# First full version of a four-phase hybrid block (decayed latent attention, gated channel mix, rotary causal attention, gated channel mix) with hand-placed semaphores on five engines

A Trainium2 kernel in raw Bass, reviewed for correctness before it was run.

## The reference

~~~python
import numpy as np
import jax
import jax.numpy as jnp
def _softmax(x, axis=-1):
    return jax.nn.softmax(x, axis=axis)
def _gelu(x):
    return jax.nn.gelu(x, approximate=True)
def _silu(x):
    return jax.nn.silu(x)
def _sigmoid(x):
    return jax.nn.sigmoid(x)
def _layernorm(x, axis=-1, eps=1e-05):
    m = jnp.mean(x, axis=axis, keepdims=True)
    v = jnp.var(x, axis=axis, keepdims=True)
    return (x - m) / jnp.sqrt(v + eps)
def _scatter_add(tgt, idx, src, axis=0):
    return tgt.at[idx].add(src)
def _segment_sum(src, seg, n):
    return jax.ops.segment_sum(src, seg, n)
kernel_name = 'mk_hybrid_d1_jaxref_r8_16ada8'
def setup_inputs(seed: int=0):
    np.random.seed(seed)
    _w = jnp.asarray
    def _L0_attn_a_setup():
        import jax, jax.numpy as jnp
        import numpy as np
        D_MODEL = 128
        N_HEADS = 16
        HEAD_DIM = D_MODEL // N_HEADS
        D_LATENT = 32
        LAMBDA_DECAY = 0.01
        TIME_STEP = 0.01
        CLAMP = 10000.0
        def _reference_tuple_inner(x, Wq, Wk, Wv, Wo, W_down_kv, W_up_k, W_up_v):
            B, S, _ = x.shape
            q = x @ Wq
            k = x @ Wk
            v = x @ Wv
            latent_kv = (k + v) @ W_down_kv
            k_rec = latent_kv @ W_up_k
            v_rec = latent_kv @ W_up_v
            def heads(t):
                return t.reshape(B, S, N_HEADS, HEAD_DIM).transpose(0, 2, 1, 3)
            qh, kh, vh = (heads(q), heads(k_rec), heads(v_rec))
            scale = 1.0 / (jnp.sqrt(jnp.float32(D_MODEL)) + 1e-08)
            scores = jnp.einsum('bhqd,bhkd->bhqk', qh, kh) * scale
            scores = jnp.clip(jnp.nan_to_num(scores, nan=-1000000000.0), -CLAMP, CLAMP)
            idx = jnp.arange(S, dtype=jnp.float32)
            decay = jnp.exp(-LAMBDA_DECAY * TIME_STEP * jnp.abs(idx[:, None] - idx[None, :]))
            scores = scores * decay[None, None, :, :]
            scores = jnp.clip(jnp.nan_to_num(scores, nan=-1000000000.0), -CLAMP, CLAMP)
            attn = jax.nn.softmax(scores, axis=-1)
            out = jnp.einsum('bhqk,bhkd->bhqd', attn, vh)
            out = out.transpose(0, 2, 1, 3).reshape(B, S, D_MODEL)
            return (out @ Wo, latent_kv)
        key = jax.random.key(seed)
        ks = jax.random.split(key, 8)
        B, S = (2, 256)
        def w(k, i, o):
            return jax.random.normal(k, (i, o), dtype=jnp.float32) * 0.02
        return {'x': jax.random.normal(ks[0], (B, S, D_MODEL), dtype=jnp.float32), 'Wq': w(ks[1], D_MODEL, D_MODEL), 'Wk': w(ks[2], D_MODEL, D_MODEL), 'Wv': w(ks[3], D_MODEL, D_MODEL), 'Wo': w(ks[4], D_MODEL, D_MODEL), 'W_down_kv': w(ks[5], D_MODEL, D_LATENT), 'W_up_k': w(ks[6], D_LATENT, D_MODEL), 'W_up_v': w(ks[7], D_LATENT, D_MODEL)}
    _L0_attn_a_in = _L0_attn_a_setup()
    def _L0_attn_b_setup():
        import jax, jax.numpy as jnp
        import numpy as np
        B, S, D = (2, 256, 128)
        H = 16
        HD = D // H
        THETA = 1000.0
        SCALE = 0.02
        def _rope(t, cos, sin):
            even = t[..., ::2]
            odd = t[..., 1::2]
            return jnp.concatenate([even * cos - odd * sin, odd * cos + even * sin], axis=-1)
        key = jax.random.key(seed)
        k0, k1, k2, k3, k4 = jax.random.split(key, 5)
        x = jax.random.normal(k0, (B, S, D), dtype=jnp.float32)
        wq = SCALE * jax.random.normal(k1, (D, D), dtype=jnp.float32)
        wk = SCALE * jax.random.normal(k2, (D, HD), dtype=jnp.float32)
        wv = SCALE * jax.random.normal(k3, (D, HD), dtype=jnp.float32)
        wo = SCALE * jax.random.normal(k4, (D, D), dtype=jnp.float32)
        return {'x': x, 'wq': wq, 'wk': wk, 'wv': wv, 'wo': wo}
    _L0_attn_b_in = _L0_attn_b_setup()
    def _L0_ffn_setup():
        import jax, jax.numpy as jnp
        import numpy as np
        DIM = 128
        def _reference_tuple_inner(x, W_r, W_k, W_v, mu_r, mu_k):
            B, T, C = x.shape
            x_prev = jnp.concatenate([jnp.zeros((B, 1, C), x.dtype), x[:, :-1, :]], axis=1)
            xr = mu_r * x + (1.0 - mu_r) * x_prev
            xk = mu_k * x + (1.0 - mu_k) * x_prev
            r = jax.nn.sigmoid(jnp.einsum('btc,dc->btd', xr, W_r))
            k = jnp.einsum('btc,dc->btd', xk, W_k)
            k_act = jnp.square(jax.nn.relu(k))
            out = r * jnp.einsum('btc,dc->btd', k_act, W_v)
            new_state = x[:, -1, :]
            return (out, new_state)
        key = jax.random.key(seed)
        ks = jax.random.split(key, 6)
        B, T, C = (8, 256, DIM)
        x = jax.random.normal(ks[0], (B, T, C), dtype=jnp.float32)
        s = 1.0 / np.sqrt(C)
        W_r = jax.random.uniform(ks[1], (C, C), jnp.float32, -s, s)
        W_k = jax.random.uniform(ks[2], (C, C), jnp.float32, -s, s)
        W_v = jax.random.uniform(ks[3], (C, C), jnp.float32, -s, s)
        mu_r = jax.random.uniform(ks[4], (C,), jnp.float32)
        mu_k = jax.random.uniform(ks[5], (C,), jnp.float32)
        return {'x': x, 'W_r': W_r, 'W_k': W_k, 'W_v': W_v, 'mu_r': mu_r, 'mu_k': mu_k}
    _L0_ffn_in = _L0_ffn_setup()
    _d = {'L0_attn_a_x': _L0_attn_a_in['x'], 'L0_attn_a_Wq': _L0_attn_a_in['Wq'], 'L0_attn_a_Wk': _L0_attn_a_in['Wk'], 'L0_attn_a_Wv': _L0_attn_a_in['Wv'], 'L0_attn_a_Wo': _L0_attn_a_in['Wo'], 'L0_attn_a_W_down_kv': _L0_attn_a_in['W_down_kv'], 'L0_attn_a_W_up_k': _L0_attn_a_in['W_up_k'], 'L0_attn_a_W_up_v': _L0_attn_a_in['W_up_v'], 'L0_attn_b_wq': _L0_attn_b_in['wq'], 'L0_attn_b_wk': _L0_attn_b_in['wk'], 'L0_attn_b_wv': _L0_attn_b_in['wv'], 'L0_attn_b_wo': _L0_attn_b_in['wo'], 'L0_ffn_W_r': _L0_ffn_in['W_r'], 'L0_ffn_W_k': _L0_ffn_in['W_k'], 'L0_ffn_W_v': _L0_ffn_in['W_v'], 'L0_ffn_mu_r': _L0_ffn_in['mu_r'], 'L0_ffn_mu_k': _L0_ffn_in['mu_k']}
    _x0 = _d['L0_attn_a_x']
    _d['L0_attn_a_x'] = jax.random.normal(jax.random.fold_in(jax.random.key(seed), 1), (8, 512, 128), dtype=_x0.dtype)
    del _x0
    return _d
def reference(L0_attn_a_x, L0_attn_a_Wq, L0_attn_a_Wk, L0_attn_a_Wv, L0_attn_a_Wo, L0_attn_a_W_down_kv, L0_attn_a_W_up_k, L0_attn_a_W_up_v, L0_attn_b_wq, L0_attn_b_wk, L0_attn_b_wv, L0_attn_b_wo, L0_ffn_W_r, L0_ffn_W_k, L0_ffn_W_v, L0_ffn_mu_r, L0_ffn_mu_k):
    def _L0_attn_a_ref(x, Wq, Wk, Wv, Wo, W_down_kv, W_up_k, W_up_v):
        import jax, jax.numpy as jnp
        import numpy as np
        D_MODEL = 128
        N_HEADS = 16
        HEAD_DIM = D_MODEL // N_HEADS
        D_LATENT = 32
        LAMBDA_DECAY = 0.01
        TIME_STEP = 0.01
        CLAMP = 10000.0
        def _reference_tuple_inner(x, Wq, Wk, Wv, Wo, W_down_kv, W_up_k, W_up_v):
            B, S, _ = x.shape
            q = x @ Wq
            k = x @ Wk
            v = x @ Wv
            latent_kv = (k + v) @ W_down_kv
            k_rec = latent_kv @ W_up_k
            v_rec = latent_kv @ W_up_v
            def heads(t):
                return t.reshape(B, S, N_HEADS, HEAD_DIM).transpose(0, 2, 1, 3)
            qh, kh, vh = (heads(q), heads(k_rec), heads(v_rec))
            scale = 1.0 / (jnp.sqrt(jnp.float32(D_MODEL)) + 1e-08)
            scores = jnp.einsum('bhqd,bhkd->bhqk', qh, kh) * scale
            scores = jnp.clip(jnp.nan_to_num(scores, nan=-1000000000.0), -CLAMP, CLAMP)
            idx = jnp.arange(S, dtype=jnp.float32)
            decay = jnp.exp(-LAMBDA_DECAY * TIME_STEP * jnp.abs(idx[:, None] - idx[None, :]))
            scores = scores * decay[None, None, :, :]
            scores = jnp.clip(jnp.nan_to_num(scores, nan=-1000000000.0), -CLAMP, CLAMP)
            attn = jax.nn.softmax(scores, axis=-1)
            out = jnp.einsum('bhqk,bhkd->bhqd', attn, vh)
            out = out.transpose(0, 2, 1, 3).reshape(B, S, D_MODEL)
            return (out @ Wo, latent_kv)
        return _reference_tuple_inner(x, Wq, Wk, Wv, Wo, W_down_kv, W_up_k, W_up_v)[0]
    def _L0_attn_b_ref(x, wq, wk, wv, wo):
        import jax, jax.numpy as jnp
        import numpy as np
        B, S, D = (2, 256, 128)
        H = 16
        HD = D // H
        THETA = 1000.0
        SCALE = 0.02
        def _rope(t, cos, sin):
            even = t[..., ::2]
            odd = t[..., 1::2]
            return jnp.concatenate([even * cos - odd * sin, odd * cos + even * sin], axis=-1)
        b, s, d = x.shape
        freqs = 1.0 / THETA ** (jnp.arange(0, HD, 2, dtype=jnp.float32) / HD)
        ang = jnp.arange(s, dtype=jnp.float32)[:, None] * freqs[None, :]
        cos, sin = (jnp.cos(ang), jnp.sin(ang))
        q = (x @ wq.T).reshape(b, s, H, HD).transpose(0, 2, 1, 3)
        k = x @ wk
        v = x @ wv
        q = _rope(q, cos[None, None], sin[None, None])
        k = _rope(k, cos[None], sin[None])
        scores = jnp.einsum('bhqd,bkd->bhqk', q, k) / np.float32(np.sqrt(HD))
        causal = jnp.triu(jnp.ones((s, s), dtype=bool), 1)
        scores = jnp.where(causal[None, None], -jnp.inf, scores)
        w = jax.nn.softmax(scores, axis=-1)
        out = jnp.einsum('bhqk,bkd->bhqd', w, v)
        out = out.transpose(0, 2, 1, 3).reshape(b, s, d)
        return out @ wo.T
    def _L0_ffn_ref(x, W_r, W_k, W_v, mu_r, mu_k):
        import jax, jax.numpy as jnp
        import numpy as np
        DIM = 128
        def _reference_tuple_inner(x, W_r, W_k, W_v, mu_r, mu_k):
            B, T, C = x.shape
            x_prev = jnp.concatenate([jnp.zeros((B, 1, C), x.dtype), x[:, :-1, :]], axis=1)
            xr = mu_r * x + (1.0 - mu_r) * x_prev
            xk = mu_k * x + (1.0 - mu_k) * x_prev
            r = jax.nn.sigmoid(jnp.einsum('btc,dc->btd', xr, W_r))
            k = jnp.einsum('btc,dc->btd', xk, W_k)
            k_act = jnp.square(jax.nn.relu(k))
            out = r * jnp.einsum('btc,dc->btd', k_act, W_v)
            new_state = x[:, -1, :]
            return (out, new_state)
        return _reference_tuple_inner(x, W_r, W_k, W_v, mu_r, mu_k)[0]
    x = L0_attn_a_x
    x = x + _L0_attn_a_ref(_layernorm(x, axis=-1), L0_attn_a_Wq, L0_attn_a_Wk, L0_attn_a_Wv, L0_attn_a_Wo, L0_attn_a_W_down_kv, L0_attn_a_W_up_k, L0_attn_a_W_up_v)
    x = x + _L0_ffn_ref(_layernorm(x, axis=-1), L0_ffn_W_r, L0_ffn_W_k, L0_ffn_W_v, L0_ffn_mu_r, L0_ffn_mu_k)
    x = x + _L0_attn_b_ref(_layernorm(x, axis=-1), L0_attn_b_wq, L0_attn_b_wk, L0_attn_b_wv, L0_attn_b_wo)
    x = x + _L0_ffn_ref(_layernorm(x, axis=-1), L0_ffn_W_r, L0_ffn_W_k, L0_ffn_W_v, L0_ffn_mu_r, L0_ffn_mu_k)
    return x
_drawn_inputs = setup_inputs
def setup_inputs(seed=0):
    import zlib
    import numpy as np
    out = dict(_drawn_inputs(seed))
    spreads = {}
    factors = {'L0_attn_a_Wq': 8.0,
     'L0_attn_a_Wk': 8.0,
     'L0_attn_a_Wv': 8.0,
     'L0_attn_a_Wo': 8.0,
     'L0_attn_a_W_down_kv': 8.0,
     'L0_attn_a_W_up_k': 8.0,
     'L0_attn_a_W_up_v': 8.0,
     'L0_attn_b_wq': 8.0,
     'L0_attn_b_wk': 8.0,
     'L0_attn_b_wv': 8.0,
     'L0_attn_b_wo': 8.0,
     'L0_ffn_mu_r': 12.088}
    for name, (base, spread) in spreads.items():
        noise = np.random.default_rng([zlib.crc32(name.encode()), seed]).standard_normal(out[name].shape)
        drawn = base * np.exp(spread * noise) if base else spread * noise
        out[name] = jnp.asarray(drawn.astype(out[name].dtype))
    for name, factor in factors.items():
        out[name] = (out[name] * factor).astype(out[name].dtype)
    return out
~~~

## The kernel

A first version; none has passed the check yet.

The kernel keeps the whole residual `X` in SBUF and runs four phases over eight batch items in hardware loops, storing the result once at the end. The latent key and value projections are folded into `w_kk` and `w_vv` up front, rotary embedding is done with column-swapped weight copies, and heads are selected by masking the query channels. The vector engine does normalisation statistics, masking and evacuation, the Pool engine computes the reciprocal standard deviation with `pow`, the scalar engine does Exp and Tanh, and the tensor engine does all projections and transposes. Each hand-over has its own counting semaphore, with wait values computed from the loop indices.

~~~python
import numpy as np
import concourse.bass as bass
import concourse.mybir as mybir
from contextlib import ExitStack
F32 = mybir.dt.float32
ALU = mybir.AluOpType
ACT = mybir.ActivationFunctionType
AX = mybir.AxisListType
P = 128
B, S = 8, 512
TILES = S // P
H, HD = 16, 8
LAT = 32
CLAMP = 10000.0
EPS = 1e-5
SCALE_A = float(np.float32(1.0) / (np.sqrt(np.float32(P)) + np.float32(1e-8)))
SCALE_B = float(np.float32(1.0) / np.float32(np.sqrt(HD)))
WEIGHTS = ["wq_a", "wk_a", "wv_a", "wo_a", "w_down", "w_up_k", "w_up_v", "wq_b", "wq_b_swapped",
           "wk_b", "wk_b_swapped", "wv_b", "wo_b", "w_r", "w_k", "w_v", "mu_r", "mu_k"]
TABLES = ["identity", "head_mask", "decay", "causal", "rope_cos", "rope_sin"]
def build(nc, dram, out):
    with ExitStack() as ctx:
        def sb(name, shape, dt=F32):
            return ctx.enter_context(nc.sbuf_tensor(name, shape, dt))
        def bank(name):
            return ctx.enter_context(nc.psum_tensor(name, [P, 512], F32))
        def sem(name):
            return ctx.enter_context(nc.semaphore(name))
        X = sb("residual", [P, B, TILES, P])
        w = {n: sb(n + "_sb", list(dram[n].shape)) for n in WEIGHTS + TABLES}
        w_sum = sb("w_sum", [P, P])
        w_sum_t = sb("w_sum_t", [P, P])
        w_lat_t = sb("w_lat_t", [LAT, P])
        w_kk = sb("w_kk", [P, P])
        w_vv = sb("w_vv", [P, P])
        mu_rest = sb("mu_rest", [P, 2])
        half = sb("minus_half", [P, TILES])
        stats = sb("stats", [P, TILES, 6])
        moments = sb("moments", [P, TILES, 2])
        var_eps = sb("var_eps", [P, TILES])
        rstd = sb("rstd", [P, TILES])
        normed = sb("normed", [P, TILES, P])
        xt = sb("xt", [P, 1 + S])
        q_t = sb("q_t", [P, S])
        k_t = sb("k_t", [P, S])
        rot = sb("rot", [P, S])
        v_sb = sb("v_sb", [P, TILES, P])
        q_head = sb("q_head", [P, S])
        w1 = sb("w1", [P, S])
        w2 = sb("w2", [P, S])
        row_max = sb("row_max", [P, 1])
        neg_max = sb("neg_max", [P, 1])
        probs = sb("probs", [P, S])
        probs_t = sb("probs_t", [P, TILES, P])
        row_sum = sb("row_sum", [P, 1])
        row_inv = sb("row_inv", [P, 1])
        o_sb = sb("o_sb", [P, TILES, P])
        o_t = sb("o_t", [P, S])
        mix_r = sb("mix_r", [P, S])
        mix_k = sb("mix_k", [P, S])
        part_r = sb("part_r", [P, S])
        part_k = sb("part_k", [P, S])
        relu_k = sb("relu_k", [P, S])
        act_k = sb("act_k", [P, S])
        gate = sb("gate", [P, S])
        gated = sb("gated", [P, S])
        ps_t, ps_q, ps_k, ps_v, ps_q2, ps_k2, ps_s, ps_o = [
            bank("ps_" + n) for n in ("t", "q", "k", "v", "q2", "k2", "s", "o")]
        loaded = sem("loaded")
        x_loaded = sem("x_loaded")
        names = ("const_ready w_summed w_sum_tr w_sum_copied lat_done lat_copied kv_folded kv_copied "
                 "stats_done moments_done var_done rstd_done normed_done xt_done xt_copied "
                 "proj_done rot_step proj_copied head_picked scores_done w_step weighted max_done "
                 "exp_done pt_done pt_copied sum_step o_done o_scaled ot_done ot_copied wo_done "
                 "x_done mix_step mixed k_done relu_done k_acted ffn_done gate_done gated_done stored")
        s = {n: sem(n) for n in names.split()}
        block = ctx.enter_context(nc.Block())
        N_LOADS = len(WEIGHTS) + len(TABLES)
        PHASES = ["a", "ffn", "b", "ffn"]
        ATT = {0: 0, 2: 1}
        FFN = {1: 0, 3: 1}
        @block.sync
        def _(sp):
            for t in WEIGHTS + TABLES:
                sp.dma_start(w[t][:], dram[t]).then_inc(loaded, 16)
            sp.dma_start(X[:], dram["x"].rearrange("b (t p) d -> p b t d", p=P)).then_inc(x_loaded, 16)
            sp.wait_ge(s["x_done"], 4 * B)
            sp.dma_start(out.rearrange("b (t p) d -> p b t d", p=P), X[:]).then_inc(s["stored"], 16)
            sp.wait_ge(s["stored"], 16)
        @block.gpsimd
        def _(pool):
            pool.memset(half[:], -0.5).then_inc(s["const_ready"], 1)
            pool.wait_ge(s["const_ready"], 3)
            for phase in range(4):
                with pool.Fori(0, B) as b:
                    n = b + (phase * B + 1)
                    pool.wait_ge(s["moments_done"], n)
                    pool.tensor_scalar(var_eps[:], moments[:, :, 1], EPS, None, ALU.add).then_inc(s["var_done"], 1)
                    pool.wait_ge(s["var_done"], n)
                    pool.tensor_tensor(rstd[:], var_eps[:], half[:], ALU.pow).then_inc(s["rstd_done"], 1)
        @block.scalar
        def _(act):
            for phase in range(4):
                with act.Fori(0, B) as b:
                    if phase in ATT:
                        with act.Fori(0, H) as h:
                            for qt in range(TILES):
                                m = ((ATT[phase] * B + b) * H + h) * TILES + (qt + 1)
                                act.wait_ge(s["max_done"], m)
                                act.activation(probs[:], w2[:], ACT.Exp, bias=neg_max[:]).then_inc(s["exp_done"], 1)
                    else:
                        act.wait_ge(s["ffn_done"], b + (FFN[phase] * B + 1))
                        act.activation(gate[:], ps_q[:], ACT.Tanh, scale=0.5).then_inc(s["gate_done"], 1)
        @block.tensor
        def _(pe):
            ident = w["identity"]
            pe.wait_ge(loaded, 16 * N_LOADS)
            pe.wait_ge(s["w_summed"], 1)
            pe.transpose(ps_t[:, 0:P], w_sum[:], ident[:]).then_inc(s["w_sum_tr"], 1)
            pe.wait_ge(s["w_sum_copied"], 1)
            pe.matmul(ps_q[0:LAT, 0:P], w["w_down"][:], w_sum_t[:], start=True, stop=True).then_inc(s["lat_done"], 1)
            pe.wait_ge(s["lat_copied"], 1)
            pe.matmul(ps_k[:, 0:P], w_lat_t[:], w["w_up_k"][:], start=True, stop=True)
            pe.matmul(ps_v[:, 0:P], w_lat_t[:], w["w_up_v"][:], start=True, stop=True).then_inc(s["kv_folded"], 1)
            pe.wait_ge(s["kv_copied"], 1)
            def transposed(n):
                pe.wait_ge(s["normed_done"], n)
                for t in range(TILES):
                    last = pe.transpose(ps_t[:, t * P:(t + 1) * P], normed[:, t, :], ident[:])
                last.then_inc(s["xt_done"], 1)
            for phase in range(4):
                with pe.Fori(0, B) as b:
                    n = b + (phase * B + 1)
                    transposed(n)
                    if phase in ATT:
                        a = ATT[phase]
                        na = b + (a * B + 1)
                        pe.wait_ge(s["xt_copied"], n)
                        xs = xt[:, 1:1 + S]
                        wq, wk = (w["wq_a"], w_kk) if a == 0 else (w["wq_b"], w["wk_b"])
                        wv, nv = (w_vv, P) if a == 0 else (w["wv_b"], HD)
                        pe.matmul(ps_q[:], wq[:], xs, start=True, stop=True)
                        pe.matmul(ps_k[:], wk[:], xs, start=True, stop=True)
                        if a:
                            pe.matmul(ps_q2[:], w["wq_b_swapped"][:], xs, start=True, stop=True)
                            pe.matmul(ps_k2[:], w["wk_b_swapped"][:], xs, start=True, stop=True)
                        for t in range(TILES):
                            last = pe.matmul(ps_v[:, t * P:t * P + nv], xt[:, 1 + t * P:1 + (t + 1) * P], wv[:],
                                             start=True, stop=True)
                        last.then_inc(s["proj_done"], 1)
                        pe.wait_ge(s["proj_copied"], na)
                        with pe.Fori(0, H) as h:
                            pe.wait_ge(s["head_picked"], (a * B + b) * H + h + 1)
                            for qt in range(TILES):
                                m = ((a * B + b) * H + h) * TILES + (qt + 1)
                                pe.matmul(ps_s[:], q_head[:, qt * P:(qt + 1) * P], k_t[:], start=True, stop=True)\
                                  .then_inc(s["scores_done"], 1)
                                pe.wait_ge(s["exp_done"], m)
                                for t in range(TILES):
                                    last = pe.transpose(ps_t[:, t * P:(t + 1) * P], probs[:, t * P:(t + 1) * P], ident[:])
                                last.then_inc(s["pt_done"], 1)
                                pe.wait_ge(s["pt_copied"], m)
                                for t in range(TILES):
                                    v = v_sb[:, t, bass.ds(h * HD, HD)] if a == 0 else v_sb[:, t, 0:HD]
                                    last = pe.matmul(ps_o[:, 0:HD], probs_t[:, t, :], v,
                                                     start=(t == 0), stop=(t == TILES - 1))
                                last.then_inc(s["o_done"], 1)
                                pe.wait_ge(s["o_scaled"], m)
                        for t in range(TILES):
                            last = pe.transpose(ps_t[:, t * P:(t + 1) * P], o_sb[:, t, :], ident[:])
                        last.then_inc(s["ot_done"], 1)
                        pe.wait_ge(s["ot_copied"], na)
                        wo = w["wo_a"] if a == 0 else w["wo_b"]
                        for t in range(TILES):
                            last = pe.matmul(ps_v[:, t * P:(t + 1) * P], o_t[:, t * P:(t + 1) * P], wo[:],
                                             start=True, stop=True)
                        last.then_inc(s["wo_done"], 1)
                    else:
                        nf = b + (FFN[phase] * B + 1)
                        pe.wait_ge(s["mixed"], nf)
                        pe.matmul(ps_k[:], w["w_k"][:], mix_k[:], start=True, stop=True).then_inc(s["k_done"], 1)
                        for t in range(TILES):
                            pe.matmul(ps_q[:, t * P:(t + 1) * P], mix_r[:, t * P:(t + 1) * P], w["w_r"][:],
                                      start=True, stop=True)
                        pe.wait_ge(s["k_acted"], nf)
                        for t in range(TILES):
                            last = pe.matmul(ps_v[:, t * P:(t + 1) * P], act_k[:, t * P:(t + 1) * P], w["w_v"][:],
                                             start=True, stop=True)
                        last.then_inc(s["ffn_done"], 1)
        @block.vector
        def _(dve):
            dve.memset(xt[:, 0:1], 0.0).then_inc(s["const_ready"], 1)
            dve.memset(v_sb[:], 0.0).then_inc(s["const_ready"], 1)
            dve.wait_ge(loaded, 16 * N_LOADS)
            dve.tensor_tensor(w_sum[:], w["wk_a"][:], w["wv_a"][:], ALU.add).then_inc(s["w_summed"], 1)
            for i, mu in enumerate(("mu_r", "mu_k")):
                dve.tensor_scalar(mu_rest[:, i:i + 1], w[mu][:], -1.0, 1.0, ALU.mult, ALU.add).then_inc(s["const_ready"], 1)
            dve.wait_ge(s["w_sum_tr"], 1)
            dve.tensor_copy(w_sum_t[:], ps_t[:, 0:P]).then_inc(s["w_sum_copied"], 1)
            dve.wait_ge(s["lat_done"], 1)
            dve.tensor_copy(w_lat_t[:], ps_q[0:LAT, 0:P]).then_inc(s["lat_copied"], 1)
            dve.wait_ge(s["kv_folded"], 1)
            dve.tensor_copy(w_kk[:], ps_k[:, 0:P])
            dve.tensor_copy(w_vv[:], ps_v[:, 0:P]).then_inc(s["kv_copied"], 1)
            dve.wait_ge(s["const_ready"], 5)
            dve.wait_ge(s["kv_copied"], 1)
            dve.wait_ge(x_loaded, 16)
            for phase in range(4):
                with dve.Fori(0, B) as b:
                    n = b + (phase * B + 1)
                    if phase:
                        dve.wait_ge(s["x_done"], n - B)
                    for t in range(TILES):
                        last = dve.bn_stats(stats[:, t, :], X[:, b, t, :])
                    last.then_inc(s["stats_done"], 1)
                    dve.wait_ge(s["stats_done"], n)
                    for t in range(TILES):
                        last = dve.bn_aggr(moments[:, t, :], stats[:, t, :])
                    last.then_inc(s["moments_done"], 1)
                    dve.wait_ge(s["rstd_done"], n)
                    for t in range(TILES):
                        last = dve.tensor_scalar(normed[:, t, :], X[:, b, t, :], moments[:, t, 0:1], rstd[:, t:t + 1],
                                                 ALU.subtract, ALU.mult)
                    last.then_inc(s["normed_done"], 1)
                    dve.wait_ge(s["xt_done"], n)
                    dve.tensor_copy(xt[:, 1:1 + S], ps_t[:]).then_inc(s["xt_copied"], 1)
                    if phase in ATT:
                        a = ATT[phase]
                        na = b + (a * B + 1)
                        dve.wait_ge(s["proj_done"], na)
                        if a == 0:
                            dve.tensor_copy(q_t[:], ps_q[:])
                            dve.tensor_copy(k_t[:], ps_k[:])
                            dve.tensor_copy(v_sb[:].rearrange("p t d -> p (t d)"), ps_v[:]).then_inc(s["proj_copied"], 1)
                        else:
                            c, sn = w["rope_cos"], w["rope_sin"]
                            k0 = b * 4
                            dve.tensor_tensor(q_t[:], ps_q[:], c[:], ALU.mult)
                            dve.tensor_tensor(rot[:], ps_q2[:], sn[:], ALU.mult).then_inc(s["rot_step"], 1)
                            dve.wait_ge(s["rot_step"], k0 + 1)
                            dve.tensor_tensor(q_t[:], q_t[:], rot[:], ALU.add).then_inc(s["rot_step"], 1)
                            dve.wait_ge(s["rot_step"], k0 + 2)
                            dve.tensor_tensor(k_t[:], ps_k[:], c[:], ALU.mult)
                            dve.tensor_tensor(rot[:], ps_k2[:], sn[:], ALU.mult).then_inc(s["rot_step"], 1)
                            dve.wait_ge(s["rot_step"], k0 + 3)
                            dve.tensor_tensor(k_t[:], k_t[:], rot[:], ALU.add).then_inc(s["rot_step"], 1)
                            dve.tensor_copy(v_sb[:, :, 0:HD], ps_v[:].rearrange("p (t d) -> p t d", d=P)[:, :, 0:HD])\
                               .then_inc(s["proj_copied"], 1)
                        dve.wait_ge(s["proj_copied"], na)
                        with dve.Fori(0, H) as h:
                            mh = (a * B + b) * H + h
                            dve.tensor_scalar(q_head[:], q_t[:], w["head_mask"][:, bass.ds(h, 1)], None, ALU.mult)\
                               .then_inc(s["head_picked"], 1)
                            for qt in range(TILES):
                                m = mh * TILES + (qt + 1)
                                dve.wait_ge(s["scores_done"], m)
                                if a == 0:
                                    dve.tensor_scalar(w1[:], ps_s[:], SCALE_A, -CLAMP, ALU.mult, ALU.max)\
                                       .then_inc(s["w_step"], 1)
                                    dve.wait_ge(s["w_step"], m)
                                    dve.scalar_tensor_tensor(w2[:], w1[:], CLAMP, w["decay"][:, qt, :], ALU.min, ALU.mult)\
                                       .then_inc(s["weighted"], 1)
                                else:
                                    dve.scalar_tensor_tensor(w2[:], ps_s[:], SCALE_B, w["causal"][:, qt, :],
                                                             ALU.mult, ALU.min).then_inc(s["weighted"], 1)
                                dve.wait_ge(s["weighted"], m)
                                dve.reduce_max(row_max[:], w2[:], AX.X).then_inc(s["sum_step"], 1)
                                dve.wait_ge(s["sum_step"], m * 3 - 2)
                                dve.tensor_scalar(neg_max[:], row_max[:], -1.0, None, ALU.mult).then_inc(s["max_done"], 1)
                                dve.wait_ge(s["exp_done"], m)
                                dve.reduce_sum(row_sum[:], probs[:], AX.X).then_inc(s["sum_step"], 1)
                                dve.wait_ge(s["sum_step"], m * 3 - 1)
                                dve.reciprocal(row_inv[:], row_sum[:]).then_inc(s["sum_step"], 1)
                                dve.wait_ge(s["pt_done"], m)
                                dve.tensor_copy(probs_t[:].rearrange("p t d -> p (t d)"), ps_t[:]).then_inc(s["pt_copied"], 1)
                                dve.wait_ge(s["o_done"], m)
                                dve.wait_ge(s["sum_step"], m * 3)
                                dve.tensor_scalar(o_sb[:, qt, bass.ds(h * HD, HD)], ps_o[:, 0:HD], row_inv[:], None,
                                                  ALU.mult).then_inc(s["o_scaled"], 1)
                        dve.wait_ge(s["ot_done"], na)
                        dve.tensor_copy(o_t[:], ps_t[:]).then_inc(s["ot_copied"], 1)
                        dve.wait_ge(s["wo_done"], na)
                        dve.tensor_tensor(X[:, b, :, :].rearrange("p t d -> p (t d)"), ps_v[:],
                                          X[:, b, :, :].rearrange("p t d -> p (t d)"), ALU.add).then_inc(s["x_done"], 1)
                    else:
                        nf = b + (FFN[phase] * B + 1)
                        dve.wait_ge(s["xt_copied"], n)
                        dve.tensor_scalar(part_r[:], xt[:, 0:S], mu_rest[:, 0:1], None, ALU.mult)
                        dve.tensor_scalar(part_k[:], xt[:, 0:S], mu_rest[:, 1:2], None, ALU.mult).then_inc(s["mix_step"], 1)
                        dve.wait_ge(s["mix_step"], nf)
                        dve.scalar_tensor_tensor(mix_r[:], xt[:, 1:1 + S], w["mu_r"][:], part_r[:], ALU.mult, ALU.add)
                        dve.scalar_tensor_tensor(mix_k[:], xt[:, 1:1 + S], w["mu_k"][:], part_k[:], ALU.mult, ALU.add)\
                           .then_inc(s["mixed"], 1)
                        dve.wait_ge(s["k_done"], nf)
                        dve.tensor_scalar(relu_k[:], ps_k[:], 0.0, None, ALU.max).then_inc(s["relu_done"], 1)
                        dve.wait_ge(s["relu_done"], nf)
                        dve.tensor_tensor(act_k[:], relu_k[:], relu_k[:], ALU.mult).then_inc(s["k_acted"], 1)
                        dve.wait_ge(s["gate_done"], nf)
                        dve.scalar_tensor_tensor(gated[:], gate[:], 1.0, ps_v[:], ALU.add, ALU.mult)\
                           .then_inc(s["gated_done"], 1)
                        dve.wait_ge(s["gated_done"], nf)
                        xb = X[:, b, :, :].rearrange("p t d -> p (t d)")
                        dve.scalar_tensor_tensor(xb, gated[:], 0.5, xb, ALU.mult, ALU.add).then_inc(s["x_done"], 1)
def tables():
    i = np.arange(S, dtype=np.float32)
    dist = np.abs(i[:, None] - i[None, :])
    decay = np.exp(np.float32(-0.01 * 0.01) * dist).astype(np.float32)
    causal = np.where(i[:, None] >= i[None, :], np.float32(3.0e38), np.float32(-3.0e38)).astype(np.float32)
    freqs = (np.float32(1.0) / np.float32(1000.0) ** (np.arange(0, HD, 2, dtype=np.float32) / np.float32(HD)))
    ang = i[None, :] * freqs[:, None].astype(np.float32)
    cos, sin = np.cos(ang), np.sin(ang)
    rows = np.arange(P)
    by_tile = lambda m: np.ascontiguousarray(m.reshape(TILES, P, S).transpose(1, 0, 2))
    return {
        "identity": np.eye(P, dtype=np.float32),
        "head_mask": (rows[:, None] // HD == np.arange(H)[None, :]).astype(np.float32),
        "decay": by_tile(decay),
        "causal": by_tile(causal),
        "rope_cos": np.tile(np.concatenate([cos, cos]), (H, 1)).astype(np.float32),
        "rope_sin": np.tile(np.concatenate([-sin, sin]), (H, 1)).astype(np.float32),
    }
def kernel(**inputs):
    import concourse.bacc as bacc
    from concourse.bass_utils import run_bass_kernel_spmd
    x = {k.removeprefix("L0_"): np.ascontiguousarray(v) for k, v in inputs.items()}
    split = np.array([*range(0, HD, 2), *range(1, HD, 2)])
    swap = np.array([*range(1, HD, 2), *range(0, HD, 2)])
    heads = (np.arange(H) * HD)[:, None]
    wq_b = x["attn_b_wq"].T
    wk_b = x["attn_b_wk"]
    arrays = {
        "x": x["attn_a_x"], "wq_a": x["attn_a_Wq"], "wk_a": x["attn_a_Wk"], "wv_a": x["attn_a_Wv"],
        "wo_a": x["attn_a_Wo"], "w_down": x["attn_a_W_down_kv"], "w_up_k": x["attn_a_W_up_k"],
        "w_up_v": x["attn_a_W_up_v"],
        "wq_b": wq_b[:, (heads + split).ravel()], "wq_b_swapped": wq_b[:, (heads + swap).ravel()],
        "wk_b": np.tile(wk_b[:, split], (1, H)), "wk_b_swapped": np.tile(wk_b[:, swap], (1, H)),
        "wv_b": x["attn_b_wv"], "wo_b": x["attn_b_wo"].T,
        "w_r": x["ffn_W_r"].T, "w_k": x["ffn_W_k"].T, "w_v": x["ffn_W_v"].T,
        "mu_r": x["ffn_mu_r"].reshape(P, 1), "mu_k": x["ffn_mu_k"].reshape(P, 1),
        **tables(),
    }
    arrays = {k: np.ascontiguousarray(v) for k, v in arrays.items()}
    nc = bacc.Bacc("TRN2", target_bir_lowering=False, num_devices=1)
    dram = {k: nc.dram_tensor(k + "_dram", v.shape, mybir.dt.from_np(v.dtype), kind="ExternalInput").ap()
            for k, v in arrays.items()}
    out = nc.dram_tensor("out_0_dram", (B, S, P), F32, kind="ExternalOutput").ap()
    build(nc, dram, out)
    result = run_bass_kernel_spmd(nc, [{k + "_dram": v for k, v in arrays.items()}], core_ids=[0])
    return result.results[0]["out_0_dram"]
~~~

## The check

The check is the build for the chip, then a run in the instruction-level simulator with its race detector on. The run must end, and the outputs must be finite and agree with the reference within bounds. The ways it can end:

A. it passes
B. a data race: two accesses to the same memory (SBUF, PSUM or DRAM) that nothing orders, a PSUM bank conflict among them
C. a semaphore race: a wait that different increments can meet, or an increment or clear that is not ordered with a wait and can change what the wait sees
D. deadlock or hang: instructions wait on each other for ever, whether the build finds the cycle, the simulator stops, or the run times out
E. NaN or inf turns up in an output or on the way
F. wrong values: finite, but they differ from the reference by more than the check allows
G. a read of memory that was never written or still holds another tile's data, or an access out of bounds
H. the build refuses the kernel: no space, an operand or instruction that the hardware rules do not allow, or a check of the builder such as low-precision accumulation
I. the chip stops the program with an error

## The review, before the run

**Semaphores with one incrementer.** Most counters are raised by a single engine, so each wait names one definite increment.
- `max_done`, `exp_done`, `pt_done`, `pt_copied`, `o_done` and `o_scaled` rise once per `m`, which runs 1..512 in phase 0 and 513..1024 in phase 2.
- `sum_step` rises three times per `m`, and the waits are `m * 3 - 2`, `m * 3 - 1` and `m * 3`.
- `rot_step` rises four times per batch item, in phase 2 only, so `k0 = b * 4` is right.
- `w_step` is used only with `a == 0`, where `m` starts at 1.
- `x_done` reaches 32, which is what `sp.wait_ge(s["x_done"], 4 * B)` asks for.
- `loaded` is shared by 24 DMAs, but both waiters ask for the full 384.

**The semaphore with two incrementers.** `const_ready` is raised once by Pool (`half`) and four times by the vector engine: the `xt` column, `v_sb`, and two `mu_rest` columns.
- The vector engine waits for 5, the total, which is sound.
- Pool executes `pool.wait_ge(s["const_ready"], 3)`. It evidently means the three memsets, but nothing holds the `mu_rest` increments back until that wait has passed.
- The value 3 can come from {half, xt, v_sb} or from {xt, v_sb, mu_rest[0]} with `half` still unfinished. The wait does not prove what it was written for, and no unique set of increments meets it.
- The data is protected by another path. The vector engine waits for 5 before `bn_stats`, and Pool waits for `moments_done` before its `pow` reads `half`. A wrong number is therefore unlikely.
- A detector that requires each wait to have definite increments will still object. This place deserves the least trust.

**PSUM.** Eight tensors fill eight banks.
- `ps_t` is rewritten only after `w_sum_copied`, `xt_copied`, `pt_copied` or `ot_copied`. In the channel mix the order comes from `mixed`, which follows the `xt` copy.
- `ps_s` and `ps_o` are guarded by `o_scaled`.
- `ps_v` is reused for the output projection after `proj_copied`.
- `ps_q`, read by the Tanh, is rewritten only after `gate_done` has passed through the vector engine.
- Only `ps_o` accumulates, and its group is alone in the bank. The start flags on the other column slices clear bits, not data, as the Trainium skill's page "PSUM — Partial Sum Buffer" states.
- No vector instruction takes two PSUM tensors.

**SBUF reuse.**
- `probs` is overwritten after `max_done` m, which follows the vector engine's waits on `pt_done` and `o_done` for m-1.
- `w2` and `neg_max` wait for `exp_done`, `probs_t` for `o_done`, and `q_head` for the previous head's `scores_done`.
- `mix_r` is released by `gate_done`, which follows `ffn_done`.
- `moments` and `rstd` alternate through `rstd_done` and `moments_done`.
- Same-engine reads after writes carry a wait; `q_t`, `w_kk` and `part_r` rely on a later instruction of the same in-order engine.

**Deadlock.** Both attention and channel-mix chains run forward. `const_ready` reaches 5. No cycle found.

**Uninitialised reads.** `xt` column 0 is zeroed. With `a == 1`, only the eight written columns per tile of `ps_v` are read.

**Numerics.**
- `w_down.T @ w_sum_t` is the transposed latent weight.
- The split and swap column orders match the reference's even/odd rotation, with `[-sin, sin]`.
- The causal bound of -3e38 plus a finite bias does not overflow and gives Exp 0.
- `0.5 * (1 + tanh(r/2))` is the sigmoid.
- Weight transposes and `(1 - mu)` on the shifted columns agree with the reference.

**Build.** `pow` is a Pool tensor-tensor operation. The per-partition scalar at a run-time address, `w["head_mask"][:, bass.ds(h, 1)]`, and register-valued waits are smaller doubts. SBUF use is far below 208 KiB, and 44 semaphores fit.

Chances: A 0.20, B 0.05, C 0.58, D 0.02, E 0.01, F 0.03, G 0.02, H 0.08, I 0.01.

Forecast: C.

## The result

The version failed with a semaphore race.

~~~text
SemaphoreRace: DVE (I-541) increments semaphore 102:const_ready from 3 to 4 and is not ordered after Pool (I-85)'s wait for it >= 3, which can be met by Pool (I-82) (incremented it to 1) and also by this update: on hardware the wait may pass after either.
~~~

## The repair

A later version passed the same check. Against the failing version:

~~~diff
--- before.py
+++ after.py
@@ -35,6 +35,7 @@
         w_vv = sb("w_vv", [P, P])
         mu_rest = sb("mu_rest", [P, 2])
         half = sb("minus_half", [P, TILES])
+        eps = sb("eps", [P, TILES])
         stats = sb("stats", [P, TILES, 6])
         moments = sb("moments", [P, TILES, 2])
         var_eps = sb("var_eps", [P, TILES])
@@ -68,7 +69,7 @@
             bank("ps_" + n) for n in ("t", "q", "k", "v", "q2", "k2", "s", "o")]
         loaded = sem("loaded")
         x_loaded = sem("x_loaded")
-        names = ("const_ready w_summed w_sum_tr w_sum_copied lat_done lat_copied kv_folded kv_copied "
+        names = ("const_ready zeroed w_summed w_sum_tr w_sum_copied lat_done lat_copied kv_folded kv_copied "
                  "stats_done moments_done var_done rstd_done normed_done xt_done xt_copied "
                  "proj_done rot_step proj_copied head_picked scores_done w_step weighted max_done "
                  "exp_done pt_done pt_copied sum_step o_done o_scaled ot_done ot_copied wo_done "
@@ -89,13 +90,14 @@
             sp.wait_ge(s["stored"], 16)
         @block.gpsimd
         def _(pool):
+            pool.memset(eps[:], EPS)
             pool.memset(half[:], -0.5).then_inc(s["const_ready"], 1)
-            pool.wait_ge(s["const_ready"], 3)
+            pool.wait_ge(s["const_ready"], 1)
             for phase in range(4):
                 with pool.Fori(0, B) as b:
                     n = b + (phase * B + 1)
                     pool.wait_ge(s["moments_done"], n)
-                    pool.tensor_scalar(var_eps[:], moments[:, :, 1], EPS, None, ALU.add).then_inc(s["var_done"], 1)
+                    pool.tensor_tensor(var_eps[:], moments[:, :, 1], eps[:], ALU.add).then_inc(s["var_done"], 1)
                     pool.wait_ge(s["var_done"], n)
                     pool.tensor_tensor(rstd[:], var_eps[:], half[:], ALU.pow).then_inc(s["rstd_done"], 1)
         @block.scalar
@@ -148,8 +150,8 @@
                             last = pe.matmul(ps_v[:, t * P:t * P + nv], xt[:, 1 + t * P:1 + (t + 1) * P], wv[:],
                                              start=True, stop=True)
                         last.then_inc(s["proj_done"], 1)
-                        pe.wait_ge(s["proj_copied"], na)
                         with pe.Fori(0, H) as h:
+                            pe.wait_ge(s["proj_copied"], na)
                             pe.wait_ge(s["head_picked"], (a * B + b) * H + h + 1)
                             for qt in range(TILES):
                                 m = ((a * B + b) * H + h) * TILES + (qt + 1)
@@ -189,12 +191,12 @@
                         last.then_inc(s["ffn_done"], 1)
         @block.vector
         def _(dve):
-            dve.memset(xt[:, 0:1], 0.0).then_inc(s["const_ready"], 1)
-            dve.memset(v_sb[:], 0.0).then_inc(s["const_ready"], 1)
+            dve.memset(xt[:, 0:1], 0.0).then_inc(s["zeroed"], 1)
+            dve.memset(v_sb[:], 0.0).then_inc(s["zeroed"], 1)
             dve.wait_ge(loaded, 16 * N_LOADS)
             dve.tensor_tensor(w_sum[:], w["wk_a"][:], w["wv_a"][:], ALU.add).then_inc(s["w_summed"], 1)
             for i, mu in enumerate(("mu_r", "mu_k")):
-                dve.tensor_scalar(mu_rest[:, i:i + 1], w[mu][:], -1.0, 1.0, ALU.mult, ALU.add).then_inc(s["const_ready"], 1)
+                dve.tensor_scalar(mu_rest[:, i:i + 1], w[mu][:], -1.0, 1.0, ALU.mult, ALU.add).then_inc(s["zeroed"], 1)
             dve.wait_ge(s["w_sum_tr"], 1)
             dve.tensor_copy(w_sum_t[:], ps_t[:, 0:P]).then_inc(s["w_sum_copied"], 1)
             dve.wait_ge(s["lat_done"], 1)
@@ -202,7 +204,7 @@
             dve.wait_ge(s["kv_folded"], 1)
             dve.tensor_copy(w_kk[:], ps_k[:, 0:P])
             dve.tensor_copy(w_vv[:], ps_v[:, 0:P]).then_inc(s["kv_copied"], 1)
-            dve.wait_ge(s["const_ready"], 5)
+            dve.wait_ge(s["zeroed"], 4)
             dve.wait_ge(s["kv_copied"], 1)
             dve.wait_ge(x_loaded, 16)
             for phase in range(4):
@@ -214,6 +216,7 @@
                         last = dve.bn_stats(stats[:, t, :], X[:, b, t, :])
                     last.then_inc(s["stats_done"], 1)
                     dve.wait_ge(s["stats_done"], n)
+                    n = dve.snap(b + (phase * B + 1))
                     for t in range(TILES):
                         last = dve.bn_aggr(moments[:, t, :], stats[:, t, :])
                     last.then_inc(s["moments_done"], 1)
@@ -246,8 +249,8 @@
                             dve.tensor_tensor(k_t[:], k_t[:], rot[:], ALU.add).then_inc(s["rot_step"], 1)
                             dve.tensor_copy(v_sb[:, :, 0:HD], ps_v[:].rearrange("p (t d) -> p t d", d=P)[:, :, 0:HD])\
                                .then_inc(s["proj_copied"], 1)
-                        dve.wait_ge(s["proj_copied"], na)
                         with dve.Fori(0, H) as h:
+                            dve.wait_ge(s["proj_copied"], na)
                             mh = (a * B + b) * H + h
                             dve.tensor_scalar(q_head[:], q_t[:], w["head_mask"][:, bass.ds(h, 1)], None, ALU.mult)\
                                .then_inc(s["head_picked"], 1)
~~~

## Which parts matter

Each of these was run through the same check:

- only the part of the repair at lines 38 to 38 (from `stats = sb("stats", [P, TILES, 6])`) of the failing version: failed with a semaphore race, as before
- only the part of the repair at lines 217 to 251 (from `for t in range(TILES):`) of the failing version: failed with a semaphore race, as before
- the repair without its part at lines 98 to 153 (from `pool.tensor_scalar(var_eps[:], moments[:, :, 1], EPS, None, ALU.add).t`) of the failing version: passed the check
- the repair without its part at lines 192 to 193 (from `dve.memset(xt[:, 0:1], 0.0).then_inc(s["const_ready"], 1)`) of the failing version: failed with a semaphore race ("SemaphoreRace: Pool (I-86) waits for semaphore $102 const_ready >= 1, which can be met by Pool (I-83) (incremented it to 1) and also by DVE (I-540) (incremented it to 2), DVE (I-541) (incremented it to 3): on hardware the wait may pass after either.")
- the repair without its part at lines 197 to 205 (from `dve.tensor_scalar(mu_rest[:, i:i + 1], w[mu][:], -1.0, 1.0, ALU.mult, `) of the failing version: failed with a semaphore race, as before
- the repair without its part at lines 217 to 251 (from `for t in range(TILES):`) of the failing version: passed the check

## Why

**The fault.** `const_ready` has two engines that raise it. Pool does so once, on `pool.memset(half[:], -0.5).then_inc(s["const_ready"], 1)`. The vector engine does so four times in program order: the `xt` column, `v_sb`, then two `mu_rest` columns. The total is 5.

Pool then executes `pool.wait_ge(s["const_ready"], 3)`, which is below the total. Nothing makes the `mu_rest` increments follow that wait, because the vector engine waits only for `loaded` before them.

**How the message arises.** The tool says Pool's memset took the count to 1. The vector engine's increments then give 2 (`xt`), 3 (`v_sb`), 4 (`mu_rest` column 0) and 5. "From 3 to 4" is therefore its third increment, the first `mu_rest` column.

In that run the three memsets met the wait. If Pool's memset had finished late, `xt`, `v_sb` and the first `mu_rest` column would also have made 3. So passing the wait does not prove that `half` has been written. The vector engine's own `dve.wait_ge(s["const_ready"], 5)` asks for the total, and only one set of increments can meet it.

**What removes it.** The repair gives the vector engine a counter of its own, `zeroed`. The two memsets and the two `mu_rest` operations raise it, and the vector engine waits for 4. `const_ready` keeps one increment, Pool's, and Pool's wait becomes `>= 1`.

This is a cure. Each of these two counters is then raised by one engine and each wait on them asks for the total, so Pool's wait means that `half` is written. That wait orders the memset of `half` before the `pow`; the vector engine no longer waits for `half`.

**What the runs decide.**
- The repair without lines 192 to 193 still races. The memsets' increments stay on `const_ready`, and the tool names Pool and two vector instructions as able to meet `>= 1`.
- The repair without lines 197 to 205 still races. The `mu_rest` increments stay on `const_ready`.
- These two variants also leave a vector wait that its counter cannot reach (`zeroed` reaches 2 of 4, `const_ready` 3 of 5). The race was reported first, and whether they would then hang was not run.
- The repair without lines 98 to 153 passes, so the Pool `tensor_tensor` with `eps` and the `proj_copied` wait moved on the tensor engine are not needed.
- The repair without lines 217 to 251 passes, so the `snap` and the `proj_copied` wait moved on the vector engine are not needed. Alone, that part does not help.
- The `eps` tensor declared at line 38 does nothing alone.

**Not settled.** The name `zeroed` and the change of Pool's wait from 3 to 1 were not dropped separately. By arithmetic, keeping 3 would leave Pool waiting on a counter that ends at 1 (not run). The `zeroed` split with `>= 1`, and without `eps`, `snap` and the moved waits all together, should pass, but that combination was not run.

## On a chip

For this wait, the code shows no path to a wrong read of `half`. Pool's wait could indeed pass early, but `half` is first read by the `pow` after `moments_done`, which follows the vector engine's wait for `const_ready` 5, and 5 includes Pool's own increment. This rests on the code; no chip run is shown.

## The review in hindsight

The review chose the right letter and named the place the tool names. The deciding step was listing who raises `const_ready` and asking which sets can make 3: "{half, xt, v_sb} or … {xt, v_sb, mu_rest[0]} with `half` still unfinished". The tool's increment "from 3 to 4" is exactly that first `mu_rest` column.

It also separated the harmless data path from the ambiguous wait, and so did not read the protection of `half` through `moments_done` as a reason to pass. It noted that the waits for totals, 5 on `const_ready` and 384 on `loaded`, were sound; the tool objected to neither, and the `loaded` wait stands unchanged in the version that passed.

Its smaller doubts did not come true. Pool's `pow` and the run-time scalar address stand in the repaired version that passed, and the original Pool `tensor_scalar` stands in the run without lines 98 to 153, which passed too. No real flaw shows in the steps that led to the forecast.

## What to carry to other kernels

For every semaphore, list all incrementers on all engines and compare each wait value with the total. A wait below the total on a counter that several engines raise can be ambiguous, even when the data is safe by another path: check whether the later increments are ordered after that wait. One counter per engine, with waits on that engine's own count, removed the doubt here; for DMAs the Trainium skill's page "DMA: Bandwidth & Descriptors" asks for more, one semaphore per in-flight slot and not one per stream. When a counter is split, move every increment and change every wait value together: two runs that left some increments behind still failed.
